# A change to a kernel

A Trainium2 kernel in Tile for eight cores. Each change is traced through the code before it is run; then its result is given, and at the end why.

## The inputs

From the reference program:

~~~python
kernel_name = 'mk_sandwich_d1_jaxref_r4_3895c6'
_drawn_inputs = setup_float32
def setup_float32(seed: int=0):
    np.random.seed(seed)
    _w = jnp.asarray
    def _L0_attn_setup():
        import jax, jax.numpy as jnp
        import numpy as np
        import math
        B, S, D = (4, 512, 256)
        H = 16
        HD = D // H
        DL = 64
        LAMBDA_DECAY = 0.01
        key = jax.random.key(0)
        ks = jax.random.split(key, 8)
        sc = lambda fan_in: 1.0 / math.sqrt(fan_in)
        return {'x': jax.random.normal(ks[0], (B, S, D), dtype=jnp.float32), 'W_q': jax.random.normal(ks[1], (D, D), dtype=jnp.float32) * sc(D), 'W_k': jax.random.normal(ks[2], (D, D), dtype=jnp.float32) * sc(D), 'W_v': jax.random.normal(ks[3], (D, D), dtype=jnp.float32) * sc(D), 'W_o': jax.random.normal(ks[4], (D, D), dtype=jnp.float32) * sc(D), 'W_down_kv': jax.random.normal(ks[5], (D, DL), dtype=jnp.float32) * sc(D), 'W_up_k': jax.random.normal(ks[6], (DL, D), dtype=jnp.float32) * sc(DL), 'W_up_v': jax.random.normal(ks[7], (DL, D), dtype=jnp.float32) * sc(DL)}
    _L0_attn_in = _L0_attn_setup()
    def _L0_ffn_setup():
        import jax, jax.numpy as jnp
        import numpy as np
        HIDDEN = 256
        N_ROUTED = 16
        N_SHARED = 2
        TOP_K = 2
        MID_R = HIDDEN // 4
        MID_S = HIDDEN // 2
        key = jax.random.key(0)
        ks = jax.random.split(key, 8)
        s = 0.02
        return {'x': jax.random.normal(ks[0], (2, 256, HIDDEN), dtype=jnp.float32), 'router_w': jax.random.normal(ks[1], (HIDDEN, N_ROUTED), dtype=jnp.float32) * s, 'wg_r': jax.random.normal(ks[2], (N_ROUTED, HIDDEN, MID_R), dtype=jnp.float32) * s, 'wu_r': jax.random.normal(ks[3], (N_ROUTED, HIDDEN, MID_R), dtype=jnp.float32) * s, 'wd_r': jax.random.normal(ks[4], (N_ROUTED, MID_R, HIDDEN), dtype=jnp.float32) * s, 'wg_s': jax.random.normal(ks[5], (N_SHARED, HIDDEN, MID_S), dtype=jnp.float32) * s, 'wu_s': jax.random.normal(ks[6], (N_SHARED, HIDDEN, MID_S), dtype=jnp.float32) * s, 'wd_s': jax.random.normal(ks[7], (N_SHARED, MID_S, HIDDEN), dtype=jnp.float32) * s}
    _L0_ffn_in = _L0_ffn_setup()
    _d = {'L0_attn_x': _L0_attn_in['x'], 'L0_attn_W_q': _L0_attn_in['W_q'], 'L0_attn_W_k': _L0_attn_in['W_k'], 'L0_attn_W_v': _L0_attn_in['W_v'], 'L0_attn_W_o': _L0_attn_in['W_o'], 'L0_attn_W_down_kv': _L0_attn_in['W_down_kv'], 'L0_attn_W_up_k': _L0_attn_in['W_up_k'], 'L0_attn_W_up_v': _L0_attn_in['W_up_v'], 'L0_ffn_router_w': _L0_ffn_in['router_w'], 'L0_ffn_wg_r': _L0_ffn_in['wg_r'], 'L0_ffn_wu_r': _L0_ffn_in['wu_r'], 'L0_ffn_wd_r': _L0_ffn_in['wd_r'], 'L0_ffn_wg_s': _L0_ffn_in['wg_s'], 'L0_ffn_wu_s': _L0_ffn_in['wu_s'], 'L0_ffn_wd_s': _L0_ffn_in['wd_s']}
    _x0 = _d['L0_attn_x']
    _d['L0_attn_x'] = jax.random.normal(jax.random.fold_in(jax.random.key(0), 1), (2, 2048, 256), dtype=_x0.dtype)
    del _x0
    return _d
def setup_float32(seed=0):
    import zlib
    import numpy as np
    out = dict(_drawn_inputs(seed))
    spreads = {}
    factors = {}
    for name, (base, spread) in spreads.items():
        noise = np.random.default_rng([zlib.crc32(name.encode()), seed]).standard_normal(out[name].shape)
        drawn = base * np.exp(spread * noise) if base else spread * noise
        out[name] = jnp.asarray(drawn.astype(out[name].dtype))
    for name, factor in factors.items():
        out[name] = (out[name] * factor).astype(out[name].dtype)
    return out
def setup_inputs():
    return {k: jnp.asarray(v).astype(jnp.bfloat16) for k, v in setup_float32(0).items()}
~~~

## The kernel

This version passes the check below.

~~~python
import math
from contextlib import ExitStack
import ml_dtypes
import numpy as np
import concourse.bass as bass
from concourse import mybir
F32 = mybir.dt.float32
BF = mybir.dt.bfloat16
I32 = mybir.dt.int32
I16 = mybir.dt.int16
U32 = mybir.dt.uint32
ALU = mybir.AluOpType
ACTF = mybir.ActivationFunctionType
AX = mybir.AxisListType
LAM = 0.01
EPS = 1e-5
LIMIT = 70.0
def input_shard_spec():
    return {"L0_attn_x": ("core_a", None, None)}
def _tables():
    t = np.zeros((4, 128, 12), np.float32)
    lq = math.log(1.0 / 16.0)
    for c in range(4):
        for p in range(128):
            before = p % 32 < 16
            row = [-LAM, lq] if before else [LAM, -LAM * 511 + lq]
            row += [LAM, -LAM * 511] if before else [-LAM, 0.0]
            row += [math.exp(LAM * 511) if before else 0.0, 0.0 if before else math.exp(LAM * 511)]
            for r in (1, 2, 3):
                if c + r < 4:
                    row.append(0.0 if before else math.exp(-LAM * (512 * r - 511)))
                else:
                    row.append(math.exp(-LAM * (512 * (4 - r) - 511)) if before else 0.0)
            t[c, p, : len(row)] = row
    return t
def kernel(tc, ins, outs):
    nc = tc.nc
    np_bf = ml_dtypes.bfloat16
    x = ins["L0_attn_x"]
    out = outs[0]
    tab_d = nc.inline_tensor(_tables(), name="facs")
    ident_d = nc.inline_tensor(np.eye(128).astype(np_bf), name="ident_bf")
    identf_d = nc.inline_tensor(np.eye(128).astype(np.float32), name="ident_f32")
    jj, ii = np.meshgrid(np.arange(128), np.arange(128), indexing="ij")
    dm_d = nc.inline_tensor(np.exp(-2 * LAM * np.maximum(jj - ii, 0)).astype(np.float32), name="dmat")
    blk = np.kron(np.eye(8), np.ones((16, 16))).astype(np.float32)
    blk_d = nc.inline_tensor(blk, name="blockmask")
    with ExitStack() as es:
        wp = es.enter_context(tc.sbuf_pool(name="wp", bufs=1))
        sb = es.enter_context(tc.sbuf_pool(name="sb", bufs=2))
        pp = es.enter_context(tc.sbuf_pool(name="pp", bufs=5))
        work = [0.0]
        def mm(o, lhsT, rhs, **kw):
            k, m = lhsT.shape[0], lhsT.free_size() if hasattr(lhsT, "free_size") else int(np.prod(lhsT.shape[1:]))
            work[0] += int(np.prod(o.shape[1:])) * k / 128 * m / 128
            nc.tensor.matmul(o, lhsT=lhsT, rhs=rhs, **kw)
        def tr(o, i, idt):
            work[0] += int(np.prod(o.shape[1:])) * i.shape[0] / 128
            nc.tensor.transpose(o, i, idt)
        def W(shape, dt, name):
            return wp.tile(shape, dt, name=name)
        xs = [W([128, 4, 256], BF, f"x{r}") for r in range(4)]
        pid = nc.sync.partition_id()
        def load_x(r):
            nc.sync.dma_start(
                out=xs[r][:],
                in_=x[0, bass.ds(((pid + r) % 4) * 512, 512), :].rearrange("(a p) d -> p a d", p=128),
            )
        wk = W([128, 2, 256], BF, "wk")
        wv = W([128, 2, 256], BF, "wv")
        wq = W([128, 2, 256], BF, "wq")
        wd = W([128, 2, 64], BF, "wd")
        wuk = W([64, 256], BF, "wuk")
        wuv = W([64, 256], BF, "wuv")
        ident = W([128, 128], BF, "ident")
        identf = W([128, 128], F32, "identf")
        tab = W([128, 12], F32, "tab")
        dm = W([128, 1, 128], F32, "dm")
        load_x(0)
        nc.scalar.dma_start(out=wk[:], in_=ins["L0_attn_W_k"][:, :].rearrange("(k p) d -> p k d", p=128))
        nc.scalar.dma_start(out=wv[:], in_=ins["L0_attn_W_v"][:, :].rearrange("(k p) d -> p k d", p=128))
        nc.scalar.dma_start(out=ident[:], in_=ident_d[:, :])
        nc.sync.dma_start(
            out=tab[:], in_=tab_d[bass.ds(pid % 4, 1), :, :].rearrange("a p f -> p (a f)")
        )
        nc.scalar.dma_start(out=wd[:], in_=ins["L0_attn_W_down_kv"][:, :].rearrange("(k p) d -> p k d", p=128))
        nc.scalar.dma_start(out=wq[:], in_=ins["L0_attn_W_q"][:, :].rearrange("(k p) d -> p k d", p=128))
        nc.sync.dma_start(out=wuk[:], in_=ins["L0_attn_W_up_k"][:, :])
        nc.sync.dma_start(out=wuv[:], in_=ins["L0_attn_W_up_v"][:, :])
        load_x(1)
        nc.sync.dma_start(out=dm[:, 0, :], in_=dm_d[:, :])
        load_x(2)
        load_x(3)
        wo = W([128, 2, 256], BF, "wo")
        rw = W([128, 2, 16], BF, "rw")
        wg = W([128, 2, 1280], BF, "wg")
        wu = W([128, 2, 1280], BF, "wu")
        wdn = W([128, 10, 256], BF, "wdn")
        nc.sync.dma_start(out=identf[:], in_=identf_d[:, :])
        nc.sync.dma_start(out=wo[:], in_=ins["L0_attn_W_o"][:, :].rearrange("(k p) n -> p k n", p=128))
        nc.sync.dma_start(out=rw[:], in_=ins["L0_ffn_router_w"][:, :].rearrange("(k p) e -> p k e", p=128))
        for dst, r_, s_ in ((wg, "L0_ffn_wg_r", "L0_ffn_wg_s"), (wu, "L0_ffn_wu_r", "L0_ffn_wu_s")):
            for k in range(2):
                nc.sync.dma_start(
                    out=dst[:, k, 0:1024].rearrange("p (e m) -> p e m", m=64),
                    in_=ins[r_][:, k * 128 : (k + 1) * 128, :].rearrange("e p m -> p e m"),
                )
                nc.sync.dma_start(
                    out=dst[:, k, 1024:1280].rearrange("p (e m) -> p e m", m=128),
                    in_=ins[s_][:, k * 128 : (k + 1) * 128, :].rearrange("e p m -> p e m"),
                )
        nc.sync.dma_start(
            out=wdn[:, 0:8, :],
            in_=ins["L0_ffn_wd_r"][:, :, :].rearrange("e m d -> (e m) d").rearrange("(t p) d -> p t d", p=128),
        )
        nc.sync.dma_start(out=wdn[:, 8:10, :], in_=ins["L0_ffn_wd_s"][:, :, :].rearrange("n p d -> p n d"))
        blk = W([128, 128], F32, "blk")
        nc.sync.dma_start(out=blk[:], in_=blk_d[:, :])
        es.enter_context(
            tc.manual_schedule(
                engines={
                    mybir.EngineType.PE,
                    mybir.EngineType.Activation,
                    mybir.EngineType.DVE,
                    mybir.EngineType.Pool,
                }
            )
        )
        zero = W([128, 128], BF, "zero")
        nc.gpsimd.memset(zero[:], 0.0)
        mhalf = W([128, 4], F32, "mhalf")
        nc.vector.memset(mhalf[:], -0.5)
        warm = W([128, 4], F32, "warm")
        io512 = W([128, 512], F32, "io512")
        nc.gpsimd.iota(io512[:], pattern=[[1, 512]], base=0, channel_multiplier=0, allow_small_or_imprecise_dtypes=True)
        io16 = io512[:, 0:16]
        facq = W([128, 512], F32, "facq")
        fack = W([128, 512], F32, "fack")
        vs = W([128, 16, 16, 32], BF, "vs")
        qs = W([128, 4, 512], BF, "qs")
        kp = W([128, 4, 512], BF, "kp")
        km = W([128, 4, 512], BF, "km")
        ko = W([128, 4, 3, 512], BF, "ko")
        def banks(pool):
            def get(dt=F32):
                return pool.tile([128, 512 if dt == F32 else 1024], dt, name="w", tag="w")[:]
            return get
        def dup(ap):
            p = ap.shape[0]
            n = ap.shape[1] // 16
            return ap.rearrange("p (h d) -> p h d", d=16).unsqueeze(2).to_broadcast([p, n, 2, 16])
        def stats(blocks, name):
            n = len(blocks)
            st = sb.tile([128, n, 6], F32, name=name + "st", tag=f"st{n}", bufs=4)
            mv = sb.tile([128, n, 2], F32, name=name + "mv", tag=f"mv{n}", bufs=8)
            for i in range(n):
                nc.vector.bn_stats(st[:, i, :], blocks[i])
            for i in range(n):
                nc.vector.bn_aggr(mv[:, i, :], st[:, i, :])
            ve = sb.tile([128, n], F32, name=name + "ve", tag=f"ve{n}", bufs=4)
            nc.vector.tensor_scalar(ve[:], mv[:, :, 1], EPS, None, op0=ALU.add)
            rs = sb.tile([128, n], F32, name=name + "rs", tag=f"rs{n}", bufs=8)
            nc.gpsimd.tensor_tensor(rs[:], ve[:], mhalf[:, 0:n], op=ALU.pow)
            return mv, rs
        xns = [W([128, 4, 256], BF, f"xn{r}") for r in range(4)]
        xnT = [W([128, 2, 512], BF, f"xnT{r}") for r in range(4)]
        xst = {}
        def x_stats(r, half):
            xst[r, half] = stats([xs[r][:, 2 * half + i, :] for i in range(2)], "x")
        st4 = W([128, 4, 6], F32, "st4")
        def x_stats4(r, half):
            for i in range(2):
                nc.vector.bn_stats(st4[:, 2 * half + i, :], xs[r][:, 2 * half + i, :])
            if half:
                mv = W([128, 4, 2], F32, f"mv4{r}")
                rs = W([128, 4], F32, f"rs4{r}")
                for i in range(4):
                    nc.vector.bn_aggr(mv[:, i, :], st4[:, i, :])
                nc.vector.tensor_scalar(rs[:], mv[:, :, 1], EPS, None, op0=ALU.add)
                nc.gpsimd.tensor_tensor(rs[:], rs[:], mhalf[:], op=ALU.pow)
                for h in range(2):
                    xst[r, h] = mv[:, 2 * h : 2 * h + 2, :], rs[:, 2 * h : 2 * h + 2]
        def x_norm(r, a, eng):
            mv, rs = xst[r, a // 2]
            i = a % 2
            eng.tensor_scalar(
                xns[r][:, a, :], xs[r][:, a, :], mv[:, i, 0:1], rs[:, i : i + 1], op0=ALU.subtract, op1=ALU.mult
            )
        def x_norm_act(r, a):
            mv, rs = xst[r, a // 2]
            i = a % 2
            nb = sb.tile([128, 1], F32, name="xnb", tag="xnb", bufs=4)
            nc.gpsimd.tensor_scalar(nb[:], mv[:, i, 0:1], rs[:, i : i + 1], -1.0, op0=ALU.mult, op1=ALU.mult)
            nc.scalar.activation(
                xns[r][:, a, :], xs[r][:, a, :], ACTF.Identity, bias=nb[:, 0:1], scale=rs[:, i : i + 1]
            )
        def x_trans(r, half, bk, copy):
            p = bk(BF)
            for k in range(2):
                for i in range(2):
                    a = 2 * half + i
                    tr(
                        p[:, k * 256 + i * 128 : k * 256 + i * 128 + 128], xns[r][:, a, k * 128 : (k + 1) * 128], ident[:]
                    )
            copy(
                xnT[r][:, :, half * 256 : half * 256 + 256],
                p[:, 0:512].rearrange("p (k n) -> p k n", k=2),
            )
        def prep_x(r, bk):
            p = bk(BF)
            for k in range(2):
                for a in range(4):
                    tr(p[:, k * 512 + a * 128 : k * 512 + a * 128 + 128], xns[r][:, a, k * 128 : (k + 1) * 128], ident[:])
            yield
            nc.vector.tensor_copy(xnT[r][:].rearrange("p k n -> p (k n)"), p)
        wck = W([128, 2, 512], BF, "wck")
        wcv = W([128, 2, 256], BF, "wcv")
        wqd = W([128, 2, 512], BF, "wqd")
        def proj(p, w, r, g, c0, c1):
            for k in range(2):
                mm(
                    p[:, 0 : c1 - c0],
                    lhsT=w[:, k, g * 128 : (g + 1) * 128],
                    rhs=xnT[r][:, k, c0:c1],
                    start=k == 0,
                    stop=k == 1,
                )
        def k_out(dst, p, c0, c1, col):
            nc.vector.scalar_tensor_tensor(
                dst, p, tab[:, col : col + 1], fack[:, c0:c1], op0=ALU.mult, op1=ALU.mult
            )
        def prep_k0(g, bk):
            p = bk()
            proj(p, wck, 0, g, 0, 512)
            yield
            k_out(kp[:, g, 0:256], p[:, 0:256], 0, 256, 4)
            k_out(km[:, g, 128:512], p[:, 128:512], 128, 512, 5)
        def prep_k0_rest(g, bk):
            p = bk()
            proj(p, wck, 0, g, 256, 512)
            yield
            k_out(kp[:, g, 256:512], p[:, 0:256], 256, 512, 4)
        def prep_k(r, g, bk):
            p = bk()
            proj(p, wck, r, g, 0, 512)
            yield
            k_out(ko[:, g, r - 1, :], p, 0, 512, 5 + r)
        def prep_q(g0, half, bk):
            p = bk()
            c = slice(half * 256, half * 256 + 256)
            for g in range(2):
                proj(p[:, g * 256 : (g + 1) * 256], wqd, 0, g0 + g, c.start, c.stop)
            yield
            nc.vector.tensor_tensor(
                qs[:, g0 : g0 + 2, c],
                p.rearrange("p (g n) -> p g n", g=2),
                facq[:, c].unsqueeze(1).to_broadcast([128, 2, 256]),
                op=ALU.mult,
            )
        def prep_v(r, half, bk, copy):
            p = bk()
            for a in range(4):
                for k in range(2):
                    mm(
                        p[:, a * 128 : (a + 1) * 128],
                        lhsT=xnT[r][:, k, a * 128 : (a + 1) * 128],
                        rhs=wcv[:, k, half * 128 : half * 128 + 128],
                        start=k == 0,
                        stop=k == 1,
                    )
            yield
            copy(
                vs[:, 4 * r : 4 * r + 4, 8 * half : 8 * half + 8, 0:16],
                p.rearrange("p (a h d) -> p a h d", a=4, d=16),
            )
        units = [
            [(a, g) for g in (0, 1) for a in (0, 1)],
            [(a, g) for g in (2, 3) for a in (0, 1)],
            [(2, g) for g in range(4)],
            [(3, g) for g in range(4)],
        ]
        order = []
        for u, pairs in enumerate(units):
            if u < 2:
                order += [(a, g, r, h) for r in range(4) for a, g in pairs for h in range(4)]
            else:
                order += [(a, g, r, h) for a, g in pairs for r in range(4) for h in range(4)]
        slot = {ag: (u, i) for u, pairs in enumerate(units) for i, ag in enumerate(pairs)}
        tiles = []
        while order:
            n = 3 - len(tiles) % 2
            tiles.append(order[:n])
            order = order[n:]
        accs = {}
        def qk(ps, t, ti):
            n = 3 - ti % 2
            s = ps.tile([128, n, 512], F32, name="s", tag=f"s{n}")
            pt = pp.tile([128, n, 512], BF, name="p", tag=f"p{n}")
            for kk in range(4):
                for i, (a, g, r, h) in enumerate(t):
                    rows = slice(32 * h, 32 * h + 32)
                    cols = slice(kk * 128, kk * 128 + 128)
                    if r == 0:
                        kt = (kp if kk <= a else km)[rows, g, cols]
                    else:
                        kt = ko[rows, g, r - 1, cols]
                    mm(
                        s[:, i, cols], lhsT=kt, rhs=qs[rows, g, a * 128 : (a + 1) * 128], start=True, stop=True
                    )
            own = [i for i, (a, g, r, h) in enumerate(t) if r == 0]
            while own:
                n = sum(1 for i in own if t[i][0] == t[own[0]][0])
                a, i = t[own[0]][0], own[0]
                v = s[:, i : i + n, a * 128 : (a + 1) * 128]
                nc.vector.tensor_tensor(v, v, dm[:].to_broadcast([128, n, 128]), op=ALU.mult)
                own = own[n:]
            return pt, lambda: nc.scalar.activation(pt[:, 0 : len(t), :], s[:, 0 : len(t), :], ACTF.Exp)
        ready = {}
        def keep_warm(acc):
            for h in range(4):
                mm(
                    acc[32 * h : 32 * h + 32, :],
                    lhsT=zero[:, 0:32],
                    rhs=wck[:, 0, :],
                    start=False,
                    stop=False,
                    skip_group_check=True,
                )
        credit = [0.0]
        boost = {4: 2, 5: 2, 28: 2, 30: 2, 52: 2, 54: 2} | {i: 1 for i in range(68, 101, 4)} | {i: 1 for i in range(79, 92, 2)} | {79: 2, 81: 2}
        def pace(ti):
            credit[0] = min(credit[0] + work[0] - 1300, 500)
            work[0] = 0
            if accs and not flushed[0]:
                n = boost.get(ti, 0)
                while n > 0 or credit[0] < -256:
                    keep_warm(accs[max(accs)])
                    credit[0] += work[0]
                    work[0] = 0
                    n -= 1
            elif accs and max(accs) < 2:
                p = mbank()
                for _ in range(3):
                    mm(p, lhsT=zero[:], rhs=wck[:, 0, :], start=True, stop=True, skip_group_check=True)
            flushed[0] = False
        ready = {}
        left = {u: 16 for u in range(4)}
        flushed = [False]
        def open_acc(u):
            accs[u] = ps.tile([128, 512], F32, name="acc", tag="acc")
            mm(accs[u][:], lhsT=zero[:], rhs=wck[:, 0, :], start=True, stop=False, skip_group_check=True)
        def pv(t, pt):
            for i, b in enumerate(t):
                a, g, r, h = b
                ready.setdefault((a, g, r), {})[h] = pt[:, i, :]
                if len(ready[a, g, r]) < 4:
                    continue
                u, c = slot[a, g]
                if u not in accs:
                    open_acc(u)
                for kk in range(4):
                    for hh, p in ready[a, g, r].items():
                        mm(
                            accs[u][32 * hh : 32 * hh + 32, c * 128 : (c + 1) * 128],
                            lhsT=vs[:, 4 * r + kk, 4 * g + hh, :],
                            rhs=p[:, kk * 128 : (kk + 1) * 128],
                            start=False,
                            stop=(r, kk) == (3, 3),
                            skip_group_check=True,
                        )
                del ready[a, g, r]
                left[u] -= 1
                if u == 3 and r == 3:
                    yield u, [(a, g)]
                elif left[u] == 0:
                    flushed[0] = True
                    yield u, units[u]
        osb = [W([128, 256], BF, f"o_{a}") for a in range(4)]
        oexact = W([128, 4, 256], BF, "oexact")
        unsafe = W([128, 1], I32, "unsafe")
        def merge(a, c0, c1):
            nc.vector.copy_predicated(
                osb[a][:, c0:c1], unsafe[:].to_broadcast([128, c1 - c0]), oexact[:, a, c0:c1]
            )
        wckc = W([128, 2, 256], BF, "wckc")
        safe = W([128, 2], F32, "safe")
        ones = W([128, 128], F32, "ones")
        def bound(hf, bk):
            gram = sb.tile([128, 2, 128], BF, name="gram", tag="gram")
            z = sb.tile([128, 1], F32, name="z", tag="z")
            p = bk()
            for j, w in enumerate((wq, wckc)):
                for k in range(2):
                    c = w[:, k, hf * 128 : (hf + 1) * 128]
                    mm(p[:, j * 128 : (j + 1) * 128], lhsT=c, rhs=c, start=k == 0, stop=k == 1)
            nc.vector.tensor_tensor(
                gram[:],
                p[:, 0:256].rearrange("p (j n) -> p j n", j=2),
                blk[:].unsqueeze(1).to_broadcast([128, 2, 128]),
                op=ALU.mult,
            )
            yield
            p = bk()
            for j in range(2):
                mm(p[:, j * 128 : (j + 1) * 128], lhsT=gram[:, j, :], rhs=gram[:, 1 - j, :], start=True, stop=True)
            t = sb.tile([128, 2, 128], F32, name="gg", tag="gg")
            nc.vector.tensor_copy(t[:, 0, :], p[:, 0:128])
            nc.vector.scalar_tensor_tensor(
                t[:, 1, :], t[:, 0, :], 1.0, p[:, 128:256], op0=ALU.mult, op1=ALU.mult, accum_out=z[:]
            )
            yield
            p = bk()
            mm(p[:, 0:1], lhsT=blk[:], rhs=z[:], start=True, stop=True)
            nc.vector.tensor_scalar(safe[:, hf : hf + 1], p[:, 0:1], (LIMIT / 16) ** 4, None, op0=ALU.is_le)
            del p
            yield
        def verdict(bk):
            p = bk()
            mm(p[:, 0:2], lhsT=ones[:], rhs=safe[:], start=True, stop=True)
            cnt = W([128, 1], F32, "cnt")
            nc.vector.reduce_sum(cnt[:], p[:, 0:2], axis=AX.X)
            nc.vector.tensor_scalar(unsafe[:], cnt[:], 255.5, None, op0=ALU.is_lt)
        def exact(ps):
            after = W([128, 4, 512], I16, "every_2")
            dmT = W([128, 128], F32, "dmT")
            p = ps.tile([128, 512], F32, name="m0", tag="m0")
            nc.tensor.transpose(p[:, 0:128], dm[:, 0, :], identf[:])
            nc.vector.tensor_copy(dmT[:], p[:, 0:128])
            nc.vector.memset(km[:, :, 0:128], 0.0)
            for a in range(4):
                nc.vector.tensor_scalar(after[:, a, :], io512[:], 128.0 * a + 127.5, None, op0=ALU.is_gt)
            hmask = W([128, 4], F32, "hmask")
            for h in range(4):
                nc.vector.reduce_max(hmask[:, h : h + 1], identf[:, 32 * h : 32 * h + 32], axis=AX.X)
            P = W([128, 2048], BF, "every_0")
            PT = W([128, 16, 128], BF, "every_1")
            mx = W([128, 4], F32, "mxex")
            def head(a, g, h):
                q = sb.tile([128, 128], BF, name="qex", tag="qex")
                nc.vector.tensor_scalar(
                    q[:],
                    qs[:, bass.ds(g, 1), bass.ds(a * 128, 128)].rearrange("p o n -> p (o n)"),
                    hmask[:, bass.ds(h, 1)],
                    None,
                    op0=ALU.mult,
                )
                s3 = ps.tile([128, 3, 512], F32, name="s", tag="s3")
                s2 = ps.tile([128, 2, 512], F32, name="s", tag="s2")
                for i, w in enumerate((kp, km)):
                    kt = w[:, bass.ds(g, 1), :].rearrange("p o n -> p (o n)")
                    nc.tensor.matmul(s2[:, i, :], lhsT=q[:], rhs=kt, start=True, stop=True)
                for r in range(3):
                    kt = ko[:, bass.ds(g, 1), r, :].rearrange("p o n -> p (o n)")
                    nc.tensor.matmul(s3[:, r, :], lhsT=q[:], rhs=kt, start=True, stop=True)
                own = s2[:, 0, :]
                nc.vector.copy_predicated(
                    own, after[:, bass.ds(a, 1), :].rearrange("p o n -> p (o n)"), s2[:, 1, :]
                )
                diag = s2[:, 0, bass.ds(a * 128, 128)]
                nc.vector.tensor_tensor(diag, diag, dmT[:], op=ALU.mult)
                nc.vector.reduce_max(mx[:, 0:1], own, axis=AX.X)
                nc.vector.reduce_max(mx[:, 1:2], s3[:].rearrange("p r n -> p (r n)"), axis=AX.X)
                nc.vector.tensor_scalar(mx[:, 0:1], mx[:, 0:1], mx[:, 1:2], -1.0, op0=ALU.max, op1=ALU.mult)
                nc.scalar.activation(P[:, 0:512], own, ACTF.Exp, bias=mx[:, 0:1])
                nc.scalar.activation(P[:, 512:2048], s3[:].rearrange("p r n -> p (r n)"), ACTF.Exp, bias=mx[:, 0:1])
                for i in range(2):
                    p = ps.tile([128, 1024], BF, name=f"m{i}", tag=f"m{i}")
                    for j in range(8):
                        b = 8 * i + j
                        nc.tensor.transpose(p[:, j * 128 : (j + 1) * 128], P[:, b * 128 : (b + 1) * 128], ident[:])
                    nc.vector.tensor_copy(PT[:, 8 * i : 8 * i + 8, :].rearrange("p j n -> p (j n)"), p[:])
                o = s2[:, 1, 0:32]
                for b in range(16):
                    v = vs[:, b, bass.ds(g * 4 + h, 1), :].rearrange("p o d -> p (o d)")
                    nc.tensor.matmul(o, lhsT=PT[:, b, :], rhs=v, start=b == 0, stop=b == 15)
                nc.vector.reciprocal(mx[:, 2:3], o[:, 16:17])
                nc.vector.tensor_scalar(
                    oexact[:, bass.ds(a, 1), bass.ds(g * 64 + h * 16, 16)].rearrange("p o d -> p (o d)"),
                    o[:, 0:16],
                    mx[:, 2:3],
                    None,
                    op0=ALU.mult,
                )
            with tc.For_i(0, 4) as a:
                with tc.For_i(0, 4) as g:
                    with tc.For_i(0, 4) as h:
                        head(a, g, h)
        def norm(u, pairs, bk):
            c0, n = slot[pairs[0]][1], len(pairs)
            t = sb.tile([128, 512], F32, name="u", tag="u", bufs=5)
            nc.vector.tensor_copy(t[:, 0 : n * 128], accs[u][:, c0 * 128 : (c0 + n) * 128])
            yield "p"
            p = bk()
            for i in range(n):
                tr(p[:, i * 128 : (i + 1) * 128], t[:, i * 128 : (i + 1) * 128], identf[:])
            yield "v"
            v = p[:, 0 : n * 128].rearrange("p (h d) -> p h d", d=32)
            rc = sb.tile([128, 16], F32, name="rc", tag="rc")
            nc.vector.reciprocal(rc[:, 0 : 4 * n], v[:, :, 16])
            by = {}
            for i, (a, g) in enumerate(pairs):
                by.setdefault(a, []).append((i, g))
            for a, l in by.items():
                st = l[1][0] - l[0][0] if len(l) > 1 else 1
                m = len(l)
                i0, g0 = l[0]
                vv = p[:, 0:512].rearrange("p (c h d) -> p c h d", h=4, d=32)[:, i0 : i0 + st * (m - 1) + 1 : st, :, 0:16]
                rr = rc[:].rearrange("p (c h) -> p c h", h=4)[:, i0 : i0 + st * (m - 1) + 1 : st, :]
                nc.vector.tensor_tensor(
                    osb[a][:, g0 * 64 : (g0 + m) * 64].rearrange("p (c h d) -> p c h d", h=4, d=16),
                    vv,
                    rr.unsqueeze(3).to_broadcast([128, m, 4, 16]),
                    op=ALU.mult,
                )
                if u:
                    merge(a, 0 if u == 1 else g0 * 64, (g0 + m) * 64)
        xnb, x2Ts, mvs1 = {}, {}, {}
        late = []
        def front(blocks, bk):
            def T(a, shape, dt, name):
                return W(shape, dt, f"{name}_{a}")
            n = len(blocks)
            def turn_(srcs):
                p = bk(BF)
                for i, src in enumerate(srcs):
                    for k in range(2):
                        c = i * 256 + k * 128
                        tr(p[:, c : c + 128], src[:, k * 128 : (k + 1) * 128], ident[:])
                return p
            yield "p"
            p = turn_([osb[a] for a in blocks])
            yield "v"
            oT = sb.tile([128, 2, 256], BF, name="oT", tag="oT")
            nc.vector.tensor_copy(oT[:, 0:n, :].rearrange("p a n -> p (a n)"), p[:, 0 : n * 256])
            del p
            yield "p"
            yb = bk()
            ys = [yb[:, i * 256 : (i + 1) * 256] for i in range(n)]
            for i in range(n):
                for k in range(2):
                    mm(ys[i], lhsT=oT[:, i, k * 128 : (k + 1) * 128], rhs=wo[:, k, :], start=k == 0, stop=k == 1)
            yield "v"
            m1 = [stats([y], "y") for y in ys]
            yield "v"
            zs = []
            for a, y, (mv1, rs1) in zip(blocks, ys, m1):
                x1s = T(a, [128, 256], F32, "x1s")
                nc.vector.scalar_tensor_tensor(x1s[:], y, rs1[:, 0:1], xs[0][:, a, :], op0=ALU.mult, op1=ALU.add)
                zs.append(stats([x1s[:]], "z"))
                xnb[a] = x1s
            del ys, y, yb
            yield "v"
            if n > 1:
                yield "v"
                yield "v"
            x2s = []
            for a, (mv, rs), (mv1, rs1) in zip(blocks, zs, m1):
                x2 = T(a, [128, 256], BF, "x2")
                nc.vector.tensor_scalar(x2[:], xnb[a][:], mv[:, 0, 0:1], rs[:, 0:1], op0=ALU.subtract, op1=ALU.mult)
                x2s.append(x2)
                mvs1[a] = T(a, [128, 1], F32, "m1")
                nc.vector.tensor_tensor(mvs1[a][:], mv1[:, 0, 0:1], rs1[:, 0:1], op=ALU.mult)
            yield "p"
            p = turn_(x2s)
            yield "v"
            x2T = sb.tile([128, 4, 128], BF, name="x2T", tag="x2T")
            nc.vector.tensor_copy(x2T[:, 0 : 2 * n, :].rearrange("p a n -> p (a n)"), p[:, 0 : n * 256])
            for i, a in enumerate(blocks):
                x2Ts[a] = x2T[:, 2 * i : 2 * i + 2, :]
            del p
        everys = {}
        fins = []
        def collect(a):
            everys[a] = W([128, 8, 256], BF, f"every_{a}")
            return tc.collective(replica_groups=[list(range(8))], shared_outs=[everys[a][:]], sems=1)
        def send(cc, a, fin):
            (recv,) = cc.sems
            cc.remote_dma_broadcast_einops(everys[a][:], fin[:], remote_sem=recv, repeat="R p f -> S p R f")
            cc.wait_inc(recv, 16, acquire=[everys[a][:]])
        def store(a):
            o = out[:, :, :].rearrange("z s d -> (z s) d").rearrange("(r a p) d -> p r a d", r=8, p=128)
            nc.sync.dma_start(out=o[:, :, a, :], in_=everys[a][:])
        def ffn(a, bk):
            def T(shape, dt, name):
                return W(shape, dt, f"{name}_{a}")
            def mid(p, c, w, m, cnt):
                for i in range(cnt):
                    for k in range(2):
                        mm(
                            p[:, c + i * 128 : c + (i + 1) * 128],
                            lhsT=w[:, k, (m + i) * 128 : (m + i + 1) * 128],
                            rhs=x2Ts[a][:, k, :],
                            start=k == 0,
                            stop=k == 1,
                        )
                return p[:, c : c + cnt * 128]
            def gate(p, m, cnt):
                gp = mid(p, 0, wg, m, cnt)
                th = sb.tile([128, 512], F32, name="th", tag="th")
                nc.scalar.activation(th[:, 0 : cnt * 128], gp, ACTF.Tanh, scale=0.5)
                return gp, th
            def silu2(gp, th):
                w = gp.shape[1]
                t1 = sb.tile([128, 512], BF, name="t1", tag="t1")
                nc.vector.scalar_tensor_tensor(t1[:, 0:w], th[:, 0:w], 1.0, gp, op0=ALU.add, op1=ALU.mult)
                return t1
            hT = T([128, 10, 128], BF, "hT")
            def hv(m, cnt):
                return hT[:, m : m + cnt, :].rearrange("p a n -> p (a n)")
            comb = T([128, 16], BF, "comb")
            def topk():
                top = T([128, 8], F32, "top")
                idx = T([128, 8], U32, "idx")
                sm = T([128, 1], F32, "sm")
                den = T([128, 1], F32, "den")
                idf = T([128, 2], F32, "idf")
                wt = T([128, 2], F32, "wt")
                cb = T([128, 2, 16], F32, "cb")
                nc.vector.max_with_indices(top[:], idx[:], e[:])
                nc.vector.reduce_sum(sm[:], e[:], axis=AX.X)
                nc.vector.reduce_sum(den[:], top[:, 0:2], axis=AX.X)
                nc.vector.tensor_copy(idf[:], idx[:, 0:2])
                nc.vector.scalar_tensor_tensor(den[:], sm[:], 1e-9, den[:], op0=ALU.mult, op1=ALU.add)
                nc.vector.reciprocal(den[:], den[:])
                nc.gpsimd.tensor_scalar(wt[:], top[:, 0:2], den[:, 0:1], 0.5, op0=ALU.mult, op1=ALU.mult)
                for j in range(2):
                    nc.gpsimd.tensor_scalar(
                        cb[:, j, :], io16, idf[:, j : j + 1], wt[:, j : j + 1], op0=ALU.is_equal, op1=ALU.mult
                    )
                nc.gpsimd.tensor_tensor(comb[:], cb[:, 0, :], cb[:, 1, :], op=ALU.add)
            yield "pp"
            x1s = xnb[a]
            g8 = gate(bk(), 8, 2)
            p = bk()
            lp = p[:, 256:272]
            for k in range(2):
                mm(lp, lhsT=x2Ts[a][:, k, :], rhs=rw[:, k, :], start=k == 0, stop=k == 1)
            u8 = mid(p, 0, wu, 8, 2)
            yield "v"
            mx = T([128, 1], F32, "mx")
            nc.vector.reduce_max(mx[:], lp, axis=AX.X)
            e = T([128, 16], F32, "e")
            nc.vector.tensor_scalar(e[:], lp, mx[:, 0:1], None, op0=ALU.subtract)
            nc.scalar.activation(e[:], e[:], ACTF.Exp)
            t1 = silu2(*g8)
            nc.vector.scalar_tensor_tensor(hv(8, 2), t1[:, 0:256], 0.5, u8, op0=ALU.mult, op1=ALU.mult)
            del p, lp, g8, u8
            yield "pp"
            g0 = gate(bk(), 0, 4)
            u0 = mid(bk(), 0, wu, 0, 4)
            yield "w"
            if a == 3:
                topk()
            t1 = silu2(*g0)
            t20 = sb.tile([128, 512], BF, name="t20", tag="t20")
            nc.vector.tensor_tensor(t20[:], t1[:], u0, op=ALU.mult)
            del g0, u0
            if a < 3:
                topk()
            yield "pp"
            g4 = gate(bk(), 4, 4)
            u4 = mid(bk(), 0, wu, 4, 4)
            yield "w"
            t1 = silu2(*g4)
            t24 = sb.tile([128, 512], BF, name="t24", tag="t24")
            nc.vector.tensor_tensor(t24[:], t1[:], u4, op=ALU.mult)
            del g4, u4
            yield "pp"
            def spread(m):
                cp = bk()
                for i in range(4):
                    for j in range(2):
                        e_ = 2 * (m + i) + j
                        mm(
                            cp[64 * j : 64 * j + 64, i * 128 : (i + 1) * 128],
                            lhsT=comb[:, e_ : e_ + 1].to_broadcast([128, 64]),
                            rhs=ident[:],
                            start=True,
                            stop=True,
                            skip_group_check=True,
                        )
                return cp
            c0, c4 = spread(0), spread(4)
            yield "w"
            nc.vector.tensor_tensor(hv(0, 4), t20[:], c0, op=ALU.mult)
            nc.vector.tensor_tensor(hv(4, 4), t24[:], c4, op=ALU.mult)
            del c0, c4
            yield "p"
            y = bk()[:, 0:256]
            for j, m in enumerate((8, 9, 0, 1, 2, 3, 4, 5, 6, 7)):
                mm(y, lhsT=hT[:, m, :], rhs=wdn[:, m, :], start=j == 0, stop=m == 7)
            def last_stats():
                mv2, rs2 = stats([y], "y")
                yc = T([128, 256], F32, "yc")
                nc.vector.tensor_scalar(yc[:], y, mv2[:, 0, 0:1], None, op0=ALU.subtract)
                nc.vector.tensor_scalar(x1s[:], x1s[:], mvs1[a][:, 0:1], None, op0=ALU.subtract)
                late.append(lambda: finish(yc, rs2))
            def finish(yc, rs2):
                fin = T([128, 256], BF, "fin")
                nc.vector.scalar_tensor_tensor(fin[:], yc[:], rs2[:, 0:1], x1s[:], op0=ALU.mult, op1=ALU.add)
                if a == 3:
                    fins.append(fin)
                    return
                with collect(a) as cc:
                    send(cc, a, fin)
                store(a)
            late.append(last_stats)
        V, S, G = nc.vector, nc.scalar, nc.gpsimd
        with tc.psum_pool(name="pw", bufs=7) as pw:
            bk = banks(pw)
            S.activation(warm[:], mhalf[:], ACTF.Exp)
            pj = bk()
            def warmup(n):
                for _ in range(n):
                    mm(
                        pj[:, 0:256], lhsT=wk[:, 0, 0:128], rhs=wv[:, 0, :], start=True, stop=True, skip_group_check=True
                    )
            def run(g):
                for _ in g:
                    pass
            def wq_dup(k):
                S.copy(wqd[:, k, :].rearrange("p (h t d) -> p h t d", t=2, d=16), dup(wq[:, k, :]))
            wkvT = W([128, 2, 256], BF, "wkvT")
            p = bk()
            for dt_ in range(2):
                for k in range(2):
                    o = p[:, dt_ * 256 + k * 128 : dt_ * 256 + (k + 1) * 128]
                    mm(o, lhsT=wk[:, k, dt_ * 128 : (dt_ + 1) * 128], rhs=ident[:], start=True, stop=False)
                    mm(o, lhsT=wv[:, k, dt_ * 128 : (dt_ + 1) * 128], rhs=ident[:], start=False, stop=True)
            S.copy(wkvT[:].rearrange("p a b -> p (a b)"), p)
            S.activation(fack[:], io512[:], ACTF.Exp, bias=tab[:, 3:4], scale=tab[:, 2:3])
            x_stats(0, 0)
            x_stats(0, 1)
            wcT = W([64, 256], BF, "wcT")
            warmup(2)
            p = bk()
            for dt_ in range(2):
                mm(p[0:64, 0:256], lhsT=wd[:, dt_, :], rhs=wkvT[:, dt_, :], start=dt_ == 0, stop=dt_ == 1)
            S.copy(wcT[:], p[0:64, 0:256])
            S.activation(facq[:], io512[:], ACTF.Exp, bias=tab[:, 1:2], scale=tab[:, 0:1])
            warmup(2)
            pw0, pw1, pwv = bk(), bk(), bk()
            mm(pw0, lhsT=wcT[:, 0:128], rhs=dup(wuk[:]), start=True, stop=True)
            mm(pw1, lhsT=wcT[:, 128:256], rhs=dup(wuk[:]), start=True, stop=True)
            S.copy(wck[:, 0, :], pw0)
            for a in range(4):
                x_norm(0, a, V)
            wq_dup(0)
            x_trans(0, 0, bk, S.copy)
            S.copy(wck[:, 1, :], pw1)
            x_stats4(1, 0)
            x_trans(0, 1, bk, V.tensor_copy)
            for k in range(2):
                mm(
                    pwv[:, k * 256 : (k + 1) * 256], lhsT=wcT[:, k * 128 : (k + 1) * 128], rhs=wuv[:], start=True, stop=True
                )
            wq_dup(1)
            G.memset(vs[:, 0:4, :, 16:32], 1.0)
            x_stats4(1, 1)
            S.copy(wcv[:].rearrange("p k n -> p (k n)"), pwv)
            for a in range(2):
                x_norm_act(1, a)
            pk, pq = bk(), bk()
            proj(pk, wck, 0, 0, 0, 512)
            k_out(kp[:, 0, 0:128], pk[:, 0:128], 0, 128, 4)
            k_out(km[:, 0, 128:512], pk[:, 128:512], 128, 512, 5)
            for g in range(2):
                proj(pq[:, g * 256 : (g + 1) * 256], wqd, 0, g, 0, 256)
            V.tensor_tensor(qs[:, 0, 0:128], pq[:, 0:128], facq[:, 0:128], op=ALU.mult)
            V.tensor_tensor(qs[:, 0, 128:256], pq[:, 128:256], facq[:, 128:256], op=ALU.mult)
            k_out(kp[:, 0, 128:256], pk[:, 128:256], 128, 256, 4)
            V.tensor_tensor(qs[:, 1, 0:256], pq[:, 256:512], facq[:, 0:256], op=ALU.mult)
            for _ in range(2):
                mm(pj, lhsT=zero[:], rhs=wck[:, 0, :], start=True, stop=True, skip_group_check=True)
            x_norm(1, 2, V)
            x_norm(1, 3, V)
        G.memset(vs[:, 4:8, :, 16:32], 1.0)
        def chain(*gs):
            for g_ in gs:
                yield from g_
        pend = []
        lanes = [[], []]
        new = []
        done = [0]
        def ends(n):
            a_ = done[0]
            b_ = a_ + sum(len(t) for t, _ in pend[:n])
            return a_ // 64 != b_ // 64 or (a_ >= 192 and a_ // 16 != b_ // 16)
        def drain():
            done[0] += len(pend[0][0])
            t, pt = pend.pop(0)
            for u, pairs in pv(t, pt):
                nrm = norm(u, pairs, mbank)
                kind = next(nrm)
                if u == 1:
                    nrm = chain(nrm, front([0, 1], mbank), ffn(0, mbank), ffn(1, mbank))
                elif u == 2:
                    nrm = chain(nrm, iter(("v", "v")), front([2], mbank), ffn(2, mbank))
                new.append((u == 3, [nrm, kind]))
        def advance(lane, kinds):
            if lane and lane[0][1] in kinds:
                kind = lane[0][1]
                lane[0][1] = next(lane[0][0], None)
                if lane[0][1] is None:
                    lane.pop(0)
                return kind
        def step_v():
            l_ = late.pop(0) if late else None
            while new:
                i, e_ = new.pop(0)
                lanes[i].append(e_)
            did = [advance(lane, ("v", "w")) for lane in lanes]
            if l_:
                l_()
            return not l_ and did[0] != "w"
        def step_t():
            left_ = len(lanes[0])
            if advance(lanes[0], ("p", "pp")) != "pp":
                if len(lanes[0]) < left_:
                    advance(lanes[0], ("p",))
                else:
                    advance(lanes[1], ("p",))
        turn = [0]
        tags = ["m0", "m1"]
        def mbank(dt=F32):
            turn[0] = (turn[0] + 1) % len(tags)
            tag = tags[turn[0]]
            return ps.tile([128, 512 if dt == F32 else 1024], dt, name=tag, tag=tag)[:]
        bk = mbank
        with tc.psum_pool(name="ps", bufs=1, reuse_waits="tile") as ps:
            def x_half(r, half):
                x_stats(r, half)
                x_norm(r, 2 * half, G)
                if half:
                    G.memset(vs[:, 4 * r : 4 * r + 4, :, 16:32], 1.0)
            def guard_setup():
                G.memset(oexact[:], 0.0)
                G.memset(ones[:], 1.0)
                G.tensor_copy(
                    wckc[:].rearrange("p k (h d) -> p k h d", d=16),
                    wck[:].rearrange("p k (h t d) -> p k h t d", t=2, d=16)[:, :, :, 0, :],
                )
            VC = V.tensor_copy
            b0, b1 = bound(0, bk), bound(1, bk)
            prep = {
                1: [prep_k0(1, bk), prep_x(1, bk)],
                3: [prep_k(1, 0, bk), prep_k(1, 1, bk)],
                5: [prep_v(0, 0, bk, VC), prep_v(1, 0, bk, VC)],
                7: [prep_x(2, bk)],
                9: [prep_k(2, 0, bk), prep_k(2, 1, bk)],
                11: [prep_v(2, 0, bk, VC), prep_q(2, 0, bk)],
                13: [prep_k0(2, bk), prep_x(3, bk)],
                15: [prep_k(3, 0, bk), prep_k(3, 1, bk)],
                17: [prep_v(3, 0, bk, VC), prep_k0(3, bk)],
                19: [prep_v(0, 1, bk, VC), prep_k(1, 2, bk)],
                21: [prep_k(1, 3, bk), prep_v(1, 1, bk, VC)],
                23: [prep_k(2, 2, bk), prep_k(2, 3, bk)],
                25: [prep_v(2, 1, bk, VC), prep_k0_rest(0, bk)],
                29: [prep_k(3, 2, bk), prep_k(3, 3, bk)],
                31: [prep_v(3, 1, bk, VC), prep_k0_rest(1, bk)],
                33: [prep_k0_rest(2, bk), prep_k0_rest(3, bk)],
                35: [prep_q(0, 1, bk), prep_q(2, 1, bk)],
            }
            guard = (37, 39, 41)
            halves = {2: (2, 0), 3: (2, 1), 8: (3, 0), 9: (3, 1)}
            evict = []
            for ti, t in enumerate(tiles):
                pt, exp = qk(ps, t, ti)
                pend.append((t, pt))
                if ti % 2 == 0 or ti in prep:
                    exp()
                if ti == 50:
                    flag = nc.values_load(unsafe[0:1, 0:1], min_val=0, max_val=1)
                    with tc.If(flag == 1):
                        exact(ps)
                while evict:
                    next(evict.pop(0), None)
                if ti == 1:
                    open_acc(0)
                if ti - 2 in halves:
                    r, half = halves[ti - 2]
                    x_norm(r, 2 * half + 1, V)
                if ti in halves:
                    x_half(*halves[ti])
                if ti == 33:
                    guard_setup()
                early = ti % 2 == 0 and ti > 5 and ends(len(pend) - 2)
                light = False if early else step_v()
                if ti % 2 == 0:
                    while ti > 5 and len(pend) > 2 and not flushed[0]:
                        drain()
                    if early:
                        light = step_v()
                    if light and not late and (not lanes[0] or lanes[0][0][1] in ("p", "pp")):
                        advance(lanes[1], ("p",))
                elif ti in prep:
                    for g_ in prep[ti]:
                        next(g_)
                        evict.append(g_)
                    if ti == 1:
                        next(evict.pop(0), None)
                elif ti in guard:
                    next(b0)
                    next(b1)
                elif ti == 43:
                    verdict(bk)
                else:
                    step_t()
                if ti % 2 and ti not in prep:
                    exp()
                pace(ti)
            while pend:
                drain()
            tags[:] = ["s3", "s2", "m0", "m1", "acc"]
            turn[0] = 1
            def spin(n):
                p = mbank()
                for _ in range(n):
                    mm(p, lhsT=zero[:], rhs=wck[:, 0, :], start=True, stop=True, skip_group_check=True)
            for _, e_ in new:
                lanes[1].append(e_)
            new.clear()
            for lane in lanes:
                while lane:
                    advance(lane, ("p", "pp", "v", "w"))
            spins = {1: 2, 3: 15}
            last = chain(front([3], mbank), ffn(3, mbank))
            def advance_to(steps):
                for i in steps:
                    if next(last, None) is None:
                        break
                    if i == 2:
                        while late:
                            late.pop(0)()
                    if spins.get(i):
                        spin(spins[i])
            advance_to(range(14))
            with collect(3) as cc:
                advance_to(range(14, 20))
                while late:
                    late.pop(0)()
                send(cc, 3, fins[0])
            store(3)
~~~

## The check

Each version is built for the chip and then run in the instruction-level simulator with its race detector on. The run must end, and the outputs must be finite and agree with the reference within bounds. A version can fail by a data race, a semaphore race, a deadlock, NaN or inf, wrong values, a read of memory that it has not written, or a refusal by the build. The simulator fills memory that was never written with NaN and refuses most reads of bytes that still belong to an earlier tile. Tile gives a tile its slot at its first write; tiles of one tag take their slots in the order in which the code first writes them, while other ready work may be reordered; a deadlock over slots is found when the kernel is built.

## Change 1, to the kernel above

~~~diff
--- before.py
+++ after.py
@@ -911,10 +911,10 @@
                 pace(ti)
             while pend:
                 drain()
-            tags[:] = ["s3", "s2", "m0", "m1", "acc"]
+            tags[:] = ["s3", "s2", "m0", "m1"]
             turn[0] = 1
             def spin(n):
-                p = mbank()
+                p = ps.tile([128, 512], F32, name="acc", tag="acc")[:]
                 for _ in range(n):
                     mm(p, lhsT=zero[:], rhs=wck[:, 0, :], start=True, stop=True, skip_group_check=True)
             for _, e_ in new:
@@ -922,8 +922,9 @@
             new.clear()
             for lane in lanes:
                 while lane:
-                    advance(lane, ("p", "pp", "v", "w"))
-            spins = {1: 2, 3: 15}
+                    if advance(lane, ("p", "pp", "v", "w")) in ("p", "pp"):
+                        spin(2)
+            spins = {1: 2, 3: 11}
             last = chain(front([3], mbank), ffn(3, mbank))
             def advance_to(steps):
                 for i in steps:
~~~

### Trace

1. The diff, in order.
   - `tags` loses "acc", so the tail's `mbank` rotates over four PSUM slots: s3, s2, m0, m1.
   - `spin` takes its tile from tag "acc" of `ps` (one buffer, [128, 512] F32, one bank).
   - The lane loop calls `spin(2)` after each "p" or "pp" advance.
   - `spins[3]` drops from 15 to 11.

2. PSUM space. Tag "acc" already exists with this shape from `open_acc`. The total stays 3 + 2 + 1 + 1 + 1 = 8 banks.

3. Does a spin overwrite `accs[3]` before it is read? The only readers are the copies `nc.vector.tensor_copy(t[:, 0 : n * 128], accs[u][...])`, which stand before `yield "p"` in `norm`. `drain` runs them at once by `kind = next(nrm)`. All four unit-3 copies are therefore issued before the loop `while pend` ends. The first spin's write waits for them through the slot release. `keep_warm` runs only in `pace`, inside the tile loop.

4. Can that wait form a cycle? The last copy writes tag "u" (5 buffers). There are seven such tiles, so the seventh reuses the second, unit 1's, whose transposes ran long before. DVE reaches the copy without needing anything behind the spin on PE. Later spins wait only for earlier PE matmuls into "acc". No cycle.

5. Which generators are unfinished at the tail? 256 blocks in tiles of 3 and 2 give 103 tiles. At even ti = 2m from 52 on, 5m - 2 blocks are drained. Unit 1 ends at ti 52 and unit 2 at ti 78. Unit 3's groups end at ti 84, 92 and 98, and the last in the final drain.
   - Unit 1's chain finishes at ti 83, where unit 2's norm also takes its "p".
   - Unit 2: the two "v" delays pass by ti 86; `front([2])` runs ti 87 to 94; `ffn(2)` has "pp" at 95, 97, 99 and 101, with the last "w" at 102.
   - It then stands at its final "p".
   - Lane 1: g0 is done at 86. g1 takes "p" at 92 and "v" at 93. g2 is appended at 98, and no "p" slot reaches it, since lane 0 takes "pp" at 99 and 101 and the even trips are not light. g3 comes from the final drain.

   So lane 0 holds one "p", and lane 1 holds g2 and g3, both at "p". No bank is held half-consumed.

6. Does a four-way rotation reach ffn(2)'s `y` before `last_stats` reads it? That read sits in `late`, popped only at `i == 2`. From `turn[0] = 1`:
   - `y` takes tags[2] = m0;
   - g2 takes m1;
   - g3 takes s3;
   - `front([3])`'s first `turn_` at i = 1 takes s2.

   At i = 2 the oT copy is issued and `late` empties. At i = 3 `yb` takes m0, after `last_stats` in program order. The margin is exact: a third norm would have placed `turn_` on m0, waiting on a DVE read behind the oT copy that itself needs `turn_`. The count is two, so it closes. The spin at i = 1 no longer consumes a rotation slot, which offsets the missing tag.

7. The rest of `last`: i = 3 m0, i = 7 m1, i = 9 s3 and s2, i = 11 m0 and m1, i = 13 s3 and s2, i = 15 m0 and m1, i = 17 s3. `yb` is read through i = 5 (the x1s line) with no allocation between. Each pair is read at the following "v" or "w" step before its tag returns. At most two banks are live. The last qk tiles in s3 and s2 have their `exp()` issued, so those slots free.

8. The control change. `advance` returns the old kind or None, and every kind is in the accepted tuple, so the loop still empties each lane. When `ffn(2)` ends, `advance` pops and returns "p", then spins. `spin` is defined above the loop and `ps` is still open. The late closures are untouched, and no spin falls inside `collect(3)`, whose steps start at 14.

9. Operand legality. `zero` and `wck` are bf16 in SBUF, both written long before. The output is 512 fp32, one bank, as the Trainium skill's page on PSUM requires. The matmuls use start=True, which clears has_written bits only in the acc bank. No open accumulation group is left there: unit 3's last PV matmuls precede. Successive spins are same-engine, full-array writes, and nobody reads them. The Trainium skill's collision rule concerns another engine or different row tiles on one bank; the only other engine there is DVE copying `accs[3]`, ordered by the release in step 3.

10. Changing 15 to 11 alters only how many discarded matmuls are issued.

11. Weighing: no fault was found. The riskiest access is `turn_` at i = 1 under four tags while ffn(2)'s `y` is unread. It lands on s2, and `while late: late.pop(0)()` at i == 2 precedes the next use of m0. The reuse of "acc" is closed by `kind = next(nrm)` in `drain`. The forecast is a pass, the residual risk being the hand count of the schedule.

Verdict before the run: it passes the check (chance of passing: 93 in 100).

### Result

The version passed the check.

## Why change 1 passed

A near version deadlocked:

~~~text
concourse.bass_interp.DeadlockException: Deadlock detected!
Tile m0_3933 (needed by I-3934, InstMatmult from kernel.py::56) is waiting for a slot of tag 'm0' (without tag= or offset=, a tile's tag is its name) of pool 'ps' (bufs=1); all of that tag's slots are held by m0_3908.
If the tiles on a line above must be live at the same time, raise bufs= for their tag or give some of them another tag.
Core 0, ins I-3935, InstMatmult from kernel.py::56 deadlocked waiting for instruction I-3934, InstMatmult from kernel.py::56 to start in instruction I-3935
[cut]
~~~

From that version to this one:

~~~diff
--- before.py
+++ after.py
@@ -912,8 +912,8 @@
             while pend:
                 drain()
-            tags[:] = ["s3", "s2", "m0", "m1", "acc"]
+            tags[:] = ["s3", "s2", "m0", "m1"]
             turn[0] = 1
             def spin(n):
-                p = mbank()
+                p = ps.tile([128, 512], F32, name="acc", tag="acc")[:]
                 for _ in range(n):
                     mm(p, lhsT=zero[:], rhs=wck[:, 0, :], start=True, stop=True, skip_group_check=True)
@@ -925,5 +925,5 @@
                     if advance(lane, ("p", "pp", "v", "w")) in ("p", "pp"):
                         spin(2)
-            spins = {1: 2, 3: 10}
+            spins = {1: 2, 3: 11}
             last = chain(front([3], mbank), ffn(3, mbank))
             def advance_to(steps):
~~~

The tightest place is PSUM slot m0 in the tail. The final `y` of `ffn(2)` sits there, and its reader `last_stats` waits in `late` until `i == 2`, behind the `oT` copy of `front([3])` on DVE. A PE write to a later m0 tile closes a cycle if it is queued no later than the `turn_` transposes that this copy needs; one queued after them would only wait.

With `turn[0] = 1`, this version gives `y` m0, the two remaining norms m1 and s3, and the first `turn_` s2. `yb` takes m0 at i = 3, after `late` empties. The added spins stay out because `spin` uses `tag="acc"`, whose earlier tile's readers are issued in `drain` by `kind = next(nrm)`.

In the near version `spin` called `mbank()` over five tags. The rotation was `y` m0, spin m1, norm acc, spin s3, norm s2, spin m0. The message's ids fit, with tiles and instructions on one counter: after m0_3908 come `y`'s ten matmuls (10), a spin (3), a norm's tile and transpose (2), a spin (3), that norm's `rc` tile and three DVE instructions (4), and the next norm's tile and transpose (2), which is 24 ids; then m0_3933 with its two matmuls I-3934 and I-3935. So m0_3908 is `y`. That spin waits for `last_stats`; DVE reaches it only after the `oT` copy, which needs a transpose queued behind the spin on PE.

The slot rule comes from the message: all slots of tag m0 (bufs=1) are held. The rest of the cycle comes from the code order. The parent used `mbank()` for spins too, but had none in the lane loop.

On a chip. No chip run of this version is shown, and a pass in the simulator leaves that open.

The trace in hindsight. The forecast was right. Step 6 decided it: it follows m0 from `y` to `yb` and names the cycle a third norm would cause. Step 3 closes the other half, reuse of "acc". The near version's ids bear out step 5's count of two pending norms, each with one transpose, and the pass settles the doubt about the hand count. The recounts of 103 tiles, 5m - 2 blocks, eight banks, seven "u" tiles and the tail rotation agree. No step rested on left-out lines.

To carry over. When filler matmuls are added to a tail that rotates over single-buffer PSUM tags, replay the rotation from its start index and check that none lands on a bank whose reader is deferred behind later work; count the filler's own allocations too.
